# A change to a kernel

A Trainium2 kernel in raw Bass. Each change is traced through the code before it is run; then its result is given, and at the end why.

## The inputs

From the reference program:

~~~python
kernel_name = 'mk_adj_preln_d4_adj_512_17d222'
~~~

The reference program's inputs, by name, type and shape:

~~~text
x: float32 [128, 64, 512]
adj: float32 [128, 64, 64]
nodemask: float32 [128, 64]
L0_gnn_Wqk: float32 [512, 1024]
L0_gnn_Wv: float32 [512, 512]
L1_gnn_Wq_w: float32 [512, 512]
L1_gnn_Wq_b: float32 [512]
L1_gnn_Wk_w: float32 [512, 512]
L1_gnn_Wk_b: float32 [512]
L1_gnn_Wv_w: float32 [512, 512]
L1_gnn_Wv_b: float32 [512]
L2_gnn_Wq: float32 [512, 512]
L2_gnn_bq: float32 [512]
L2_gnn_Wk: float32 [512, 512]
L2_gnn_bk: float32 [512]
L2_gnn_Wv: float32 [512, 512]
L2_gnn_bv: float32 [512]
L2_gnn_Wo: float32 [512, 512]
L2_gnn_bo: float32 [512]
L3_gnn_Wv: float32 [512, 512]
L3_gnn_bv: float32 [512]
L3_gnn_aw: float32 [1024, 1]
L3_gnn_ab: float32 [1]
L3_gnn_Wk: float32 [3, 512, 512]
L3_gnn_bk: float32 [3, 512]
~~~

## The kernel

This version passes the check below. Parts that the changes do not touch are left out, as marked.

~~~python
import numpy as np
import concourse.bass as bass
from concourse import mybir
from contextlib import ExitStack
F = mybir.dt.float32
R = mybir.dt.float32r
ALU = mybir.AluOpType
ACT = mybir.ActivationFunctionType
AX = mybir.AxisListType.X
D = 512
NB = 128
NN = 64
TOK = NB * NN
GT = 512
NG = TOK // GT
EPS = 1e-5
HALF = [slice(0, 64), slice(64, 128)]
class Lane:
    def __init__(self, sem):
        self.sem, self.n, self.q = sem, 0, []
    def __call__(self, f, *waits, sig=True):
        self.q.append((waits, f, self.sem if sig else None, 1))
        if sig:
            self.n += 1
        return (self.sem, self.n)
    def dma(self, dst, src, sem, *waits):
        sem.n += 16
        self.q.append((waits, lambda e: e.dma_start(dst, src), sem.s, 16))
        return (sem.s, sem.n)
    def play(self, eng):
        seen = {}
# ... lines 32 to 38 left out
        for waits, f, sem, k in self.q:
            for w in waits:
# ... lines 41 to 44 left out
            if sem is not None:
                ins.then_inc(sem, k)
# ... lines 47 to 49 left out
class Slot:
    def __init__(self, t):
        self.t, self.rd = t, []
    def claim(self):
        w, self.rd = self.rd, []
        return w
    def release(self, *toks):
        self.rd.extend(toks)
class Ring:
    def __init__(self, ts):
        self.s, self.i = [Slot(t) for t in ts], 0
    def take(self):
        s = self.s[self.i % len(self.s)]
        self.i += 1
        return s
def build(nc, x, adj, nodemask, L0_gnn_Wqk, L0_gnn_Wv, L1_gnn_Wq_w, L1_gnn_Wq_b, L1_gnn_Wk_w, L1_gnn_Wk_b,
# ... lines 66 to 72 left out
    root = ExitStack()
    with root:
        def sem(name):
            return root.enter_context(nc.semaphore(name))
        P, V, A, G, S = (Lane(sem(n)) for n in ("s_pe", "s_dve", "s_act", "s_pool", "s_sp"))
        lanes = [P, V, A, G]
        NAMES = [0]
        def alloc(ctx, shape, dt=F):
            NAMES[0] += 1
            return ctx.enter_context(nc.sbuf_tensor(f"t{NAMES[0]}", shape, dt))
        banks = Ring([root.enter_context(nc.psum_tensor(f"bank{i}", [128, 512], F)) for i in range(8)])
        s_w = [DmaSem(sem(f"s_w{i}")) for i in range(32)]
        s_x = [DmaSem(sem(f"s_x{i}")) for i in range(3)]
        s_o = [DmaSem(sem(f"s_o{i}")) for i in range(3)]
        s_a = [DmaSem(sem(f"s_a{i}")) for i in range(2)]
        wsem = [0]
        def wload(lane, dst, src, *waits):
            wsem[0] += 1
            return lane.dma(dst, src, s_w[(wsem[0] - 1) % 32], *waits)
        def now():
            return [(l.sem, l.n) for l in lanes]
        def fence(dmas):
            w = now() + dmas
# ... lines 96 to 108 stand in the diff
        V(lambda e: e.memset(bones[0:64, 0:64], 1.0), a1)
        V(lambda e: e.memset(bones[64:128, 64:128], 1.0), a1)
        G(lambda e: e.affine_select(out=ident[:], in_=ident[:], compare_op=ALU.not_equal, fill=1.0, base=0,
                                    pattern=[[-1, 128]], channel_multiplier=1), a0)
        consts = [(G.sem, G.n), (V.sem, V.n)]
        def rows(w):
            return w.rearrange("(c p) n -> p c n", p=128)
        def split(hi, lo, src, *waits):
            h = A(lambda e: e.activation(hi, src, ACT.Copy), *waits)
            l = V(lambda e: e.tensor_tensor(lo, src, hi.bitcast(F), ALU.subtract), h, *waits)
            return [h, l]
        def transposed_blocks(src, cc, *waits):
            b = banks.take()
            w = b.claim()
            for r in range(4):
                tok = P(lambda e, r=r, b=b: e.transpose(b.t[:, r * 128:(r + 1) * 128],
                                                        src[:, r, cc * 128:(cc + 1) * 128], ident[:]),
                        w, consts, *waits, sig=(r == 3))
            return b, tok
        def split_transposed(hi, lo, src, *waits):
            toks = []
            for cc in range(4):
                b, tok = transposed_blocks(src, cc, *waits)
# ... lines 132 to 134 left out
        def stats(xs, t, *waits):
            s = st.take()
            a = V(lambda e: e.bn_stats(s.t[:, 0:6], xs[:, t, :]), s.claim(), *waits)
            b = V(lambda e: e.bn_aggr(s.t[:, 6:8], s.t[:, 0:6]), a)
            c = G(lambda e: e.tensor_scalar(s.t[:, 8:9], s.t[:, 7:8], EPS, None, ALU.add), b)
            d = G(lambda e: e.tensor_tensor(s.t[:, 9:10], s.t[:, 8:9], mhalf[:], ALU.pow), c, consts)
# ... lines 141 to 147 stand in the diff
        def ln(hn, xs, *waits):
# ... lines 149 to 155 stand in the diff
                for c in range(4):
                    tok = P(lambda e, c=c, b=b, h=h: e.transpose(b.t[:, c * 128:(c + 1) * 128],
                                                                 h.t[:, c * 128:(c + 1) * 128], ident[:]),
                            w, n, sig=(c == 3))
                h.release(tok)
                bv = b.t[:].rearrange("p (c n) -> p c n", c=4)
                ts = slice(t * 128, (t + 1) * 128)
                hi, lo = hT["hi"][:, :, ts], hT["lo"][:, :, ts]
                a = A(lambda e, hi=hi, bv=bv: e.activation(hi, bv, ACT.Relu), tok, free)
                l = V(lambda e, hi=hi, lo=lo, bv=bv: e.scalar_tensor_tensor(
                    lo, bv, 0.0, hi.bitcast(F), ALU.max, ALU.subtract), a, free)
# ... lines 167 to 175 stand in the diff
            os = slice(oc * 128, (oc + 1) * 128)
            for k in range(4):
                for i, (l, r) in enumerate((("hi", "hi"), ("hi", "lo"), ("lo", "hi"))):
                    tok = P(lambda e, k=k, l=l, r=r, i=i: e.matmul(
                        b.t[:], W[l][:, k, os], hT[r][:, k, :], start=(k == 0 and i == 0), stop=(k == 3 and i == 2)),
                        w, *waits, sig=(k == 3 and i == 2))
            return b, tok
        def gemm(hT, t, W, *waits, more=None):
            b = banks.take()
            w = b.claim()
            ts = slice(t * 128, (t + 1) * 128)
            todo = [(hT[l][:, k, ts], W[r][:, k, :]) for k in range(4)
                    for l, r in (("hi", "hi"), ("hi", "lo"), ("lo", "hi"))]
            late = None
            if more:
                pairs, late = more
                todo += pairs
            for i, (l, r) in enumerate(todo):
                tok = P(lambda e, i=i, l=l, r=r: e.matmul(b.t[:], l, r, start=(i == 0), stop=(i == len(todo) - 1)),
                        w, *waits, late if i >= 12 else None, sig=(i == len(todo) - 1))
            return b, tok
        def pair(ctx, n=4, w=512):
            return {"hi": alloc(ctx, [128, n, w], R), "lo": alloc(ctx, [128, n, w], R)}
        def adj_load(i, ab, g, *waits):
            for a in range(2):
                tok = S.dma(ab[HALF[a], :, HALF[a]], adj_v[g, a], s_a[i], *waits)
            return tok
        def adj_T(ab, atc, wait, free):
            b = banks.take()
            w = b.claim()
            for t in range(4):
                tok = P(lambda e, t=t: e.transpose(b.t[:, t * 128:(t + 1) * 128], ab[:, t, :], ident[:]),
                        w, wait, consts, sig=(t == 3))
            bv = b.t[:].rearrange("p (t n) -> p t n", t=4)
# ... lines 210 to 212 left out
            return tok, o
        MID = [{}, {}]
# ... lines 215 to 221 stand in the diff
            tmp = ExitStack()
            wqk = alloc(tmp, [128, 4, 1024])
# ... lines 224 to 230 stand in the diff
            l_v0 = wload(S, wv0[:], rows(L0_gnn_Wv))
            l_v1 = wload(S, wv1[:], rows(L1_gnn_Wv_w))
# ... lines 233 to 239 left out
            tok = (P.sem, P.n)
            t_mc = V(lambda e, b=b: e.tensor_copy(mcol[:], b.t[:, 0:64]), tok)
            t_bc = V(lambda e, b=b: e.tensor_copy(bcol[:], b.t[:, 64:72]), tok)
# ... lines 243 to 249 stand in the diff
                        tok = P(lambda e, b=b, w=w, col=col, bc=bc, d=d, k=k: e.matmul(
                            b.t[:, 4 + 4 * col + d:5 + 4 * col + d], w[:, k, d * 128:(d + 1) * 128],
# ... lines 252 to 259 stand in the diff
                    o = A(lambda e, b=b, dst=dst, cc=cc: e.activation(dst[:, cc, :], b.t[:], ACT.Copy), tok)
                    b.release(o)
            t_qk = o
            for name, l, r, w in (("m0", qT, kT, t_qk), ("a1", wk1, wq1, [l_q1, l_k1])):
                for dc in range(4):
                    b = banks.take()
                    c = b.claim()
                    for k in range(4):
                        tok = P(lambda e, b=b, l=l, r=r, dc=dc, k=k: e.matmul(
                            b.t[:], l[:, k, dc * 128:(dc + 1) * 128], r[:, k, :], start=(k == 0), stop=(k == 3)),
                            c, w, sig=(k == 3))
# ... lines 271 to 274 left out
            split_transposed(W["v1"]["hi"], W["v1"]["lo"], wv1, l_v1)
            tmp.close()
# ... lines 277 to 283 stand in the diff
            abd = Ring([alloc(pa, [128, 4, 128]) for _ in range(2)])
            atc = Ring([alloc(pa, [128, 4, 64]) for _ in range(2)])
# ... lines 286 to 304 stand in the diff
                i = g % 3
                X[g] = xs.take()
# ... lines 307 to 309 left out
            def ln0(g):
                if g < NG:
                    HS[g] = ln(hn, X[g].t, XT[g])
            def a1_(g):
# ... lines 314 to 317 left out
                ab, ld = AT[g]
                ac = atc.take()
# ... lines 320 to 330 stand in the diff
                        o = A(lambda e, b=b, oc=oc: e.activation(gT[l].t[:, oc, :], b.t[:], ACT.Identity,
                                                                bias=bias[:, oc:oc + 1]), tok, fr)
                    b.release(o)
                    toks.append(o)
                return toks
            def scores(l, left, right, toks):
                b = banks.take()
                w = b.claim()
                for t in range(4):
                    ts = slice(t * 128, (t + 1) * 128)
                    for k in range(4):
                        tok = P(lambda e, t=t, k=k, ts=ts: e.matmul(b.t[:, ts], left[:, k, ts], right[:, k, ts],
                                                                    start=(k == 0), stop=(k == 3)),
# ... lines 344 to 350 stand in the diff
                fr = wbd.claim()
                for h in HALF:
# ... lines 353 to 367 left out
            def a5t(g, r):
                b = banks.take()
# ... lines 370 to 414 stand in the diff
                    hi, lo = vv["hi"][:, t, :], vv["lo"][:, t, :]
                    h = A(lambda e, f=f, hi=hi: e.activation(hi, f.t[:], ACT.Copy), o, list(vfree) if t == 0 else None)
# ... lines 417 to 419 left out
                        after[t]()
                vfree.clear()
# ... lines 422 to 458 stand in the diff
                c = b.claim()
                for t in range(4):
                    for i, p in enumerate((phi, plo)):
                        tok = P(lambda e, t=t, i=i, p=p: e.matmul(b.t[:, 2 * t:2 * t + 2], p[:, t, :], onesr[:],
                                                                  start=(i == 0), stop=(i == 1)),
                                c, pt, t_or, sig=(t == 3 and i == 1))
# ... lines 465 to 481 left out
                return stored
            load(0)
# ... lines 484 to 497 stand in the diff
                    hooks = [lambda: got.update(r=a5w(g, wb)), lambda: got.update(p=a5t(g, got["r"])), lambda: None,
                             lambda: got.update(c=a5p(g, got["p"]))]
                if on1:
                    vt = b3_(g - 1, hooks)
                    pt = b4_(g - 1, gt1)
# ... lines 503 to 516 stand in the diff
            pb = ExitStack()
            W = {n: pair(pb) for n in "qkvo"}
            bqk = alloc(pb, [128, 8])
            bv2, bo2 = alloc(pb, [128, 512]), alloc(pb, [128, 512])
            tmp = ExitStack()
# ... lines 522 to 531 left out
            t_bqk = V(lambda e, b=b: e.tensor_copy(bqk[:], b.t[:, 0:8]), tok)
            b.release(t_bqk)
# ... lines 534 to 540 stand in the diff
            QA, QB = alloc(pb, [128, 4, 512]), alloc(pb, [128, 4, 512])
            KK = alloc(pb, [128, 4, 512])
# ... lines 543 to 554 stand in the diff
            for s in pbd.s:
                zero.append(G(lambda e, s=s: e.memset(s.t[:], 0.0)))
            X, XT, HS, HT, AC, PT, VT = {}, {}, {}, {}, {}, {}, {}
            def load2(g):
                if g >= NG:
                    return
                X[g] = xs.take()
                XT[g] = S.dma(X[g].t[:], mid[0][g], s_x[g % 3], X[g].claim(), MID[0][g])
                a = ac2.take()
                w = a.claim()
# ... lines 565 to 585 stand in the diff
                toks = []
                for m in range(4):
                    b, tok = gemm_T(W["q"], hT2, m, HT[g])
                    bv = b.t[:].rearrange("p (t a n) -> p t a n", t=4, a=2)
# ... lines 590 to 609 left out
            def c5(g, qk):
                res = []
                a2, at = AC[g]
                for t in range(4):
                    b = banks.take()
                    c = b.claim()
                    for m in range(4):
                        for s, q in enumerate((QA, QB)):
                            tok = P(lambda e, b=b, t=t, m=m, s=s, q=q: e.matmul(
                                b.t[:, (2 * m + s) * 64:(2 * m + s + 1) * 64], q[:, m, t * 128:(t + 1) * 128],
                                KK[:, m, t * 128 + s * 64:t * 128 + s * 64 + 64], start=True, stop=True),
# ... lines 621 to 651 stand in the diff
                bs = []
                for half in range(2):
                    b = banks.take()
                    c = b.claim()
                    for i in range(4):
                        tok = P(lambda e, b=b, i=i, half=half: e.transpose(b.t[:, i * 128:(i + 1) * 128],
                                                                           pd.t[:, half * 4 + i, :], ident[:]),
                                c, pn, sig=(i == 3))
# ... lines 660 to 666 left out
            def c4(g):
# ... lines 668 to 670 left out
                for t in range(4):
                    b, tok = gemm(hT2, t, W["v"], HT[g])
                    bv = b.t[:].rearrange("p (m c) -> p m c", m=4)
                    for dst, flip in ((VA, 0), (VB, 1)):
                        dv = dst[:, t, :].rearrange("p (m c) -> p m c", m=4)
                        for a, h in enumerate(HALF):
                            cs = HALF[a ^ flip]
                            o = V(lambda e, bv=bv, dv=dv, h=h, cs=cs: e.tensor_tensor(
                                dv[h, :, cs], bv[h, :, cs], bb[h, :, cs], ALU.add), tok, fr, zero)
# ... lines 680 to 754 stand in the diff
                   wload(S, awb[:], L3_gnn_aw.rearrange("(h d) o -> (o h) d", h=2).partition_broadcast(128)),
# ... lines 756 to 761 left out
            for k in range(4):
                for h in range(2):
# ... lines 764 to 770 stand in the diff
            q = V(lambda e: e.tensor_tensor(cst[:], cst[:], abc[:], ALU.add), q)
            q = V(lambda e: e.tensor_tensor(sc2[:], bkb[:, 0, :], bkb[:, 1, :], ALU.add), q)
# ... lines 773 to 775 left out
            xs = Ring([alloc(pc, [128, 4, 512]) for _ in range(3)])
            hn = Ring([alloc(pc, [128, 512]) for _ in range(4)])
            hT3 = [pair(pc) for _ in range(2)]
# ... lines 779 to 785 stand in the diff
            tfree = [[], []]
            Z = [pair(pc) for _ in range(2)]
            zfree = [[], []]
            yt = Ring([alloc(pc, [128, 512]) for _ in range(2)])
            zero = []
            for s in abd.s:
                zero.append(G(lambda e, s=s: e.memset(s.t[:], 0.0)))
# ... lines 793 to 799 stand in the diff
                X[g] = xs.take()
# ... lines 801 to 836 stand in the diff
                ab.release(pt)
# ... lines 838 to 851 left out
                lr = V(lambda e: e.scalar_tensor_tensor(ec.t[:], zc.t[:], 0.2, zc.t[:], ALU.mult, ALU.max), z, ec.claim())
# ... lines 853 to 877 left out
                    lo = V(lambda e, hh=hh: e.tensor_tensor(T[i]["lo"][hh, :, hh], tt.t[hh, :, :],
                                                            T[i]["hi"][hh, :, hh].bitcast(F), ALU.subtract),
                           hi, m, fr, zero)
# ... lines 881 to 888 left out
            def d234(g):
# ... lines 890 to 895 stand in the diff
                zfree[0] = []
                am = None
                fr = zfree[1]
# ... lines 899 to 921 left out
                X[g].release(o)
# ... lines 923 to 934 stand in the diff
        layers01()
# ... lines 936 to 939 left out
        def _(eng):
# ... lines 941 to 956 left out
def kernel(**inputs):
# ... lines 958 to 963 left out
    for name in _INS:
        a = _np.ascontiguousarray(inputs[name])
        arrays[f"in_{name}"] = a
        args.append(nc.dram_tensor(f"in_{name}", a.shape, _mybir.dt.from_np(a.dtype), kind="ExternalInput").ap())
    args.append(nc.dram_tensor("out_0", (NB, NN, D), F, kind="ExternalOutput").ap())
# ... lines 969 to 971 left out
~~~

## The check

Each version is built for the chip and then run in the instruction-level simulator with its race detector on. The run must end, and the outputs must be finite and agree with the reference within bounds. A version can fail by a data race, a semaphore race, a deadlock, NaN or inf, wrong values, a read of memory that it has not written, or a refusal by the build. The simulator fills memory that was never written with NaN and refuses most reads of bytes that still belong to an earlier tile.

## Change 1, to the kernel above

~~~diff
--- before.py
+++ after.py
@@ -96,13 +96,11 @@
             for l in lanes + [S]:
                 l.q.append(([w], None, None, 0))
         ident = alloc(root, [128, 128])
-        ones = alloc(root, [128, 128])
         bones = alloc(root, [128, 128])
         onesr = alloc(root, [128, 2], R)
         mhalf = alloc(root, [128, 1])
         st = Ring([alloc(root, [128, 12]) for _ in range(8)])
         a0 = G(lambda e: e.memset(ident[:], 0.0))
-        G(lambda e: e.memset(ones[:], 1.0))
         t_or = V(lambda e: e.memset(onesr[:].bitcast(F), 1.0))
         G(lambda e: e.memset(mhalf[:], -0.5))
         a1 = V(lambda e: e.memset(bones[:], 0.0))
@@ -141,7 +139,7 @@
             return s, [b, d]
         def norm(hn, xs, t, s, tok):
             h = hn.take()
-            n = V(lambda e: e.tensor_scalar(h.t[:], xs[:, t, :], s.t[:, 6:7], s.t[:, 9:10], ALU.subtract, ALU.mult),
+            n = G(lambda e: e.tensor_scalar(h.t[:], xs[:, t, :], s.t[:, 6:7], s.t[:, 9:10], ALU.subtract, ALU.mult),
                   h.claim(), tok)
             s.release(n)
             return h, n
@@ -149,7 +147,7 @@
             ss = [stats(xs, t, *waits) for t in range(4)]
             return [norm(hn, xs, t, *ss[t]) for t in range(4)]
         def features(hs, hT, free, t0=0):
-            toks = []
+            toks, ftoks = [], []
             for t, (h, n) in enumerate(hs, t0):
                 b = banks.take()
                 w = b.claim()
@@ -167,9 +165,19 @@
                 b.release(l)
                 toks += [a, l]
                 if "f" in hT:
-                    toks.append(G(lambda e, hi=hi, lo=lo, f=hT["f"][:, :, ts]: e.tensor_tensor(
+                    ftoks.append(G(lambda e, hi=hi, lo=lo, f=hT["f"][:, :, ts]: e.tensor_tensor(
                         f, hi.bitcast(F), lo.bitcast(F), ALU.add), l, free))
-            return toks
+            return toks, ftoks
+        def dot_row(out, h, n, row, junks, *waits):
+            junk = junks.take()
+            d = V(lambda e: e.scalar_tensor_tensor(junk.t[:], h.t[:], 0.0, row, ALU.max, ALU.mult, accum_out=out),
+                  n, junk.claim(), *waits)
+            junk.release(d)
+            h.release(d)
+            return d
+        def row_of(dst, ones, col, k, b):
+            w = G(lambda e: e.tensor_tensor(dst[:], ones[:], col.to_broadcast([128, 128]), ALU.mult), k)
+            return P(lambda e: e.matmul(b, dst[:], ident[:], start=True, stop=True), w, sig=True)
         def gemm_T(W, hT, oc, *waits):
             b = banks.take()
             w = b.claim()
@@ -215,7 +223,8 @@
         def layers01():
             pa = ExitStack()
             W = {n: pair(pa) for n in ("m0", "v0", "a1", "v1")}
-            ccol, ucol = alloc(pa, [128, 4]), alloc(pa, [128, 4])
+            ucol = alloc(pa, [128, 4])
+            crow = alloc(pa, [128, 512])
             s0 = alloc(pa, [128, 1])
             bv1 = alloc(pa, [128, 512])
             mcol = alloc(pa, [128, 64])
@@ -224,7 +233,10 @@
             wv0, wq1, wk1, wv1 = (alloc(tmp, [128, 4, 512]) for _ in range(4))
             qT, kT = alloc(tmp, [128, 4, 512]), alloc(tmp, [128, 4, 512])
             nm, brow = alloc(tmp, [64, 128]), alloc(tmp, [8, 128])
-            bcol, bprod = alloc(tmp, [128, 8]), alloc(tmp, [128, 4])
+            bcol, bprod, ccol = alloc(tmp, [128, 8]), alloc(tmp, [128, 4]), alloc(tmp, [128, 4])
+            cbr = [alloc(tmp, [128, 128]) for _ in range(4)]
+            ones = alloc(tmp, [128, 128])
+            t_one = G(lambda e: e.memset(ones[:], 1.0))
             l_qk = wload(S, wqk[:], rows(L0_gnn_Wqk))
             l_q1 = wload(S, wq1[:], rows(L1_gnn_Wq_w))
             l_k1 = wload(S, wk1[:], rows(L1_gnn_Wk_w))
@@ -243,7 +255,7 @@
             b.release(t_bc)
             t_bp = V(lambda e: e.tensor_tensor(bprod[:], bcol[:, 0:4], bcol[:, 4:8], ALU.mult), t_bc)
             b = banks.take()
-            P(lambda e, b=b: e.matmul(b.t[:, 0:4], ones[:], bprod[:], start=True, stop=True), b.claim(), t_bp)
+            P(lambda e, b=b: e.matmul(b.t[:, 0:4], ones[:], bprod[:], start=True, stop=True), b.claim(), t_bp, t_one)
             for col, (w, bc) in enumerate(((wk1, 0), (wq1, 4))):
                 for d in range(4):
                     for k in range(4):
@@ -252,8 +264,14 @@
                             bcol[:, bc + k:bc + k + 1], start=(k == 0), stop=(k == 3)),
                             l_q1, l_k1, sig=(k == 3))
             V(lambda e, b=b: e.tensor_reduce(s0[:], b.t[:, 0:4], AX, ALU.add), tok)
-            V(lambda e, b=b: e.tensor_copy(ccol[:], b.t[:, 4:8]), tok)
+            t_cc = V(lambda e, b=b: e.tensor_copy(ccol[:], b.t[:, 4:8]), tok)
             b.release(V(lambda e, b=b: e.tensor_copy(ucol[:], b.t[:, 8:12]), tok))
+            b = banks.take()
+            w = b.claim()
+            for k in range(4):
+                tok = row_of(cbr[k], ones, ccol[:, k:k + 1], [t_cc, t_one, w], b.t[:, k * 128:(k + 1) * 128])
+            t_cr = V(lambda e, b=b: e.tensor_copy(crow[:], b.t[:]), tok)
+            b.release(t_cr)
             for dst, half in ((qT, 0), (kT, 1)):
                 for cc in range(4):
                     b, tok = transposed_blocks(wqk[:, :, half * 512:(half + 1) * 512], cc, l_qk)
@@ -277,7 +295,7 @@
             fence([l_bv, l_nm])
             xs = Ring([alloc(pa, [128, 4, 512]) for _ in range(3)])
             hn = Ring([alloc(pa, [128, 512]) for _ in range(4)])
-            hn1 = Ring([alloc(pa, [128, 512]) for _ in range(2)])
+            hn1 = Ring([alloc(pa, [128, 512]) for _ in range(4)])
             hT = [dict(pair(pa), f=alloc(pa, [128, 4, 512])) for _ in range(2)]
             gT = [Slot(alloc(pa, [128, 4, 512])) for _ in range(2)]
             hfree = [[], []]
@@ -286,19 +304,20 @@
             wbd = Slot(alloc(pa, [128, 4, 128]))
             phi, plo = alloc(pa, [128, 4, 128], R), alloc(pa, [128, 4, 128], R)
             pfree = []
-            ex, pm = Slot(alloc(pa, [128, 4, 64])), Slot(alloc(pa, [128, 4, 64]))
+            ex = Slot(alloc(pa, [128, 4, 64]))
             vf = Ring([alloc(pa, [128, 512]) for _ in range(2)])
             vv = pair(pa)
             vfree = []
-            wS, pcol, ecol, rcol = (Slot(alloc(pa, [128, 4])) for _ in range(4))
-            zrow, erow, prow = (alloc(pa, [4, 128]) for _ in range(3))
+            wS, pcol, rcol = (Slot(alloc(pa, [128, 4])) for _ in range(3))
+            ecol = Ring([alloc(pa, [128, 8]) for _ in range(2)])
+            zrow = alloc(pa, [4, 128])
             mrow, srow, rrow = (alloc(pa, [4, 2]) for _ in range(3))
             for tl in (abd.s[0].t, abd.s[1].t, wbd.t):
                 z = G(lambda e, tl=tl: e.memset(tl[:], 0.0))
             for tl in (phi, plo):
                 zz = G(lambda e, tl=tl: e.memset(tl[:].bitcast(F), 0.0))
             zero = [z, zz]
-            X, XT, HS, HT0, HT1, AT = {}, {}, {}, {}, {}, {}
+            X, XT, HS, HT0, HT1, AT, EC = {}, {}, {}, {}, {}, {}, {}
             def load(g):
                 if g >= NG:
                     return
@@ -320,11 +339,13 @@
                 pt, o = adj_T(ab.t, ac.t, ld, ac.claim())
                 ab.release(pt)
                 AT[g] = (ac, o)
-            def g_gemm(l, w, hts, bias):
+            def g_gemm(l, w, hts, bias, half=None):
                 fr = gT[l].claim()
                 toks = []
                 for oc in range(4):
-                    b, tok = gemm_T(w, hT[l], oc, hts)
+                    if oc == 2 and half:
+                        half()
+                    b, tok = gemm_T(w, hT[l], oc, hts[0])
                     if bias is None:
                         o = A(lambda e, b=b, oc=oc: e.activation(gT[l].t[:, oc, :], b.t[:], ACT.Copy), tok, fr)
                     else:
@@ -344,7 +365,7 @@
                                 w, toks, sig=(k == 3 and t == 3))
                 return b, tok
             def a4_(g, gt):
-                b, tok = scores(0, hT[0]["f"], gT[0].t, [gt, HT0[g]])
+                b, tok = scores(0, hT[0]["f"], gT[0].t, [gt, HT0[g][1]])
                 gT[0].release(tok)
                 ac, at = AT[g]
                 bv = b.t[:].rearrange("p (t n) -> p t n", t=4)
@@ -370,45 +391,51 @@
                 tok = P(lambda e: e.transpose(b.t[0:4, 0:128], wS.t[:], ident[:]), b.claim(), r, sig=True)
                 wS.release(tok)
                 w2 = b.t[0:4, 0:128].rearrange("p (a n) -> p a n", a=2)
-                v2 = [u[:].rearrange("p (a n) -> p a n", a=2) for u in (zrow, erow, prow)]
+                z2 = zrow[:].rearrange("p (a n) -> p a n", a=2)
                 bc = [u[:].unsqueeze(2).to_broadcast([4, 2, 64]) for u in (mrow, rrow)]
                 m = V(lambda e: e.tensor_reduce(mrow[:], w2, AX, ALU.max), tok)
-                z = V(lambda e: e.tensor_tensor(v2[0], w2, bc[0], ALU.subtract), m)
+                z = V(lambda e: e.tensor_tensor(z2, w2, bc[0], ALU.subtract), m)
                 b.release(z)
-                ee = A(lambda e: e.activation(erow[:], zrow[:], ACT.Exp), z)
-                s = V(lambda e: e.tensor_reduce(srow[:], v2[1], AX, ALU.add), ee)
+                ee = A(lambda e: e.activation(zrow[:], zrow[:], ACT.Exp), z)
+                s = V(lambda e: e.tensor_reduce(srow[:], z2, AX, ALU.add), ee)
                 q = V(lambda e: e.reciprocal(rrow[:], srow[:]), s)
-                return V(lambda e: e.tensor_tensor(v2[2], v2[1], bc[1], ALU.mult), q)
+                return V(lambda e: e.tensor_tensor(z2, z2, bc[1], ALU.mult), q)
             def a5p(g, p):
                 b = banks.take()
-                tok = P(lambda e: e.transpose(b.t[:, 0:4], prow[:], ident[0:4, 0:4]), b.claim(), p, sig=True)
+                tok = P(lambda e: e.transpose(b.t[:, 0:4], zrow[:], ident[0:4, 0:4]), b.claim(), p, sig=True)
                 o = V(lambda e: e.tensor_copy(pcol.t[:], b.t[:, 0:4]), tok, pcol.claim())
                 b.release(o)
                 return o
             def a3_(g, pc):
                 ss, hs = [], []
-                fr, hfree[1] = hfree[1], []
-                HT1[g] = []
-                for t in range(4):
-                    b, tok = gemm(hT[0], t, W["v0"], HT0[g])
+                EC[g] = ecol.take()
+                w = EC[g].claim()
+                def follow(t):
+                    h, n = norm(hn1, X[g].t, t, *ss[t])
+                    d = dot_row(EC[g].t[:, t:t + 1], h, n, crow[:], vf, w, t_cr)
+                    hs.append((h, n))
+                    return d
+                for t in range(4):
+                    b, tok = gemm(hT[0], t, W["v0"], HT0[g][0])
                     xt = X[g].t[:, t, :]
                     n = V(lambda e, b=b, xt=xt, t=t: e.scalar_tensor_tensor(xt, b.t[:], pcol.t[:, t:t + 1], xt,
                                                                            ALU.mult, ALU.add), tok, pc)
                     b.release(n)
                     ss.append(stats(X[g].t, t, n))
-                    if t >= 2:
-                        HT1[g] += features(hs[t - 2:t - 1], hT[1], fr, t - 2)
                     if t >= 1:
-                        hs.append(norm(hn1, X[g].t, t - 1, *ss[t - 1]))
+                        follow(t - 1)
                 hfree[0].append(tok)
                 pcol.release(n)
-                hs.append(norm(hn1, X[g].t, 3, *ss[3]))
-                return hs, fr
-            def b1_(g, hs, fr):
-                HT1[g] += features(hs[2:], hT[1], fr, 2)
+                d = follow(3)
+                e4 = V(lambda e, s=EC[g]: e.tensor_scalar(s.t[:, 4:8], s.t[:, 0:4], s0[:], None, ALU.add), d, w)
+                EC[g] = (EC[g], e4)
+                return hs
+            def b1_(g, hs):
+                fr, hfree[1] = hfree[1], []
+                HT1[g] = features(hs, hT[1], fr)
             def b3_(g, after):
                 for t in range(4):
-                    b, tok = gemm(hT[1], t, W["v1"], HT1[g])
+                    b, tok = gemm(hT[1], t, W["v1"], HT1[g][0])
                     f = vf.take()
                     o = V(lambda e, b=b, f=f: e.tensor_tensor(f.t[:], b.t[:], bv1[:], ALU.add), tok, f.claim())
                     b.release(o)
@@ -422,37 +449,28 @@
                 hfree[1].append(tok)
                 return l
             def b4_(g, gt):
-                b, tok = scores(1, gT[1].t, hT[1]["f"], [gt, HT1[g]])
+                b, tok = scores(1, gT[1].t, hT[1]["f"], [gt, HT1[g][1]])
                 gT[1].release(tok)
-                b2 = banks.take()
-                c = b2.claim()
-                for t in range(4):
-                    for k in range(4):
-                        tk = P(lambda e, t=t, k=k: e.matmul(b2.t[:, t:t + 1], hT[1]["f"][:, k, t * 128:(t + 1) * 128],
-                                                            ccol[:, k:k + 1], start=(k == 0), stop=(k == 3)),
-                               c, sig=(k == 3 and t == 3))
-                hfree[1].append(tk)
-                ec = V(lambda e: e.tensor_scalar(ecol.t[:], b2.t[:, 0:4], s0[:], None, ALU.add), tk, ecol.claim())
-                b2.release(ec)
+                hfree[1].append(tok)
+                ec_, ec = EC[g]
                 fr = ex.claim()
                 for t in range(4):
                     for h in HALF:
                         o = A(lambda e, t=t, h=h: e.activation(
                             ex.t[h, t, :], b.t[h, t * 128 + h.start:t * 128 + h.stop], ACT.Exp,
-                            bias=ecol.t[h, t:t + 1]), tok, ec, fr)
+                            bias=ec_.t[h, 4 + t:5 + t]), tok, ec, fr)
                 b.release(o)
-                ecol.release(o)
+                ec_.release(o)
                 ac, at = AT[g]
-                m = G(lambda e: e.tensor_tensor(pm.t[:], ex.t[:], ac.t[:], ALU.mult), o, at, pm.claim())
-                ex.release(m)
+                m = G(lambda e: e.tensor_tensor(ex.t[:], ex.t[:], ac.t[:], ALU.mult), o, at)
                 ac.release(m)
                 for h in HALF:
-                    hi = A(lambda e, h=h: e.activation(phi[h, :, h], pm.t[h, :, :], ACT.Copy), m, list(pfree), zero)
+                    hi = A(lambda e, h=h: e.activation(phi[h, :, h], ex.t[h, :, :], ACT.Copy), m, list(pfree), zero)
                 for h in HALF:
-                    lo = V(lambda e, h=h: e.tensor_tensor(plo[h, :, h], pm.t[h, :, :], phi[h, :, h].bitcast(F),
+                    lo = V(lambda e, h=h: e.tensor_tensor(plo[h, :, h], ex.t[h, :, :], phi[h, :, h].bitcast(F),
                                                           ALU.subtract), hi, m, list(pfree), zero)
                 pfree.clear()
-                pm.release(lo)
+                ex.release(lo)
                 return [hi, lo]
             def b5_(g, pt, vt):
                 b = banks.take()
@@ -484,14 +502,17 @@
             load(1)
             ln0(0)
             a1_(0)
+            hs = None
             for g in range(NG + 1):
                 on0, on1 = g < NG, g >= 1
                 if on0:
-                    gt0 = g_gemm(0, W["m0"], HT0[g], None)
-                if g >= 1:
+                    gt0 = g_gemm(0, W["m0"], HT0[g], None, (lambda: b1_(g - 1, hs)) if on1 else None)
+                else:
+                    b1_(g - 1, hs)
+                if on1:
                     load(g + 1)
-                if on1:
                     gt1 = g_gemm(1, W["a1"], HT1[g - 1], ucol)
+                ln0(g + 1)
                 hooks, got = [], {}
                 if on0:
                     wb = a4_(g, gt0)
@@ -503,14 +524,11 @@
                 else:
                     for h in hooks:
                         h()
-                ln0(g + 1)
                 if on0:
-                    hs, fr = a3_(g, got["c"])
+                    hs = a3_(g, got["c"])
                 a1_(g + 1)
                 if on1:
                     MID[0][g - 1] = b5_(g - 1, pt, vt)
-                if on0:
-                    b1_(g, hs, fr)
             fence(list(MID[0].values()))
             pa.close()
         def layer2():
@@ -534,7 +552,7 @@
             tmp.close()
             fence(l_bv)
             xs = Ring([alloc(pb, [128, 4, 512]) for _ in range(3)])
-            hn = Ring([alloc(pb, [128, 512]) for _ in range(2)])
+            hn = Ring([alloc(pb, [128, 512]) for _ in range(4)])
             hT2 = pair(pb)
             h2free = []
             ac2 = Ring([alloc(pb, [128, 4, 64]) for _ in range(2)])
@@ -543,12 +561,11 @@
             qfree = []
             VA, VB = alloc(pb, [128, 4, 512]), alloc(pb, [128, 4, 512])
             va_free = []
-            zt = Ring([alloc(pb, [128, 512]) for _ in range(2)])
+            zt = Ring([alloc(pb, [128, 512]) for _ in range(4)])
             pbd = Ring([alloc(pb, [128, 8, 128]) for _ in range(4)])
             ptc = Ring([alloc(pb, [128, 8, 64]) for _ in range(4)])
-            cT = pair(pb)
-            cfree = []
-            sm = Ring([alloc(pb, [128, 24]) for _ in range(2)])
+            cT = Ring([pair(pb, 4, 128) for _ in range(3)])
+            sm = Ring([alloc(pb, [128, 24]) for _ in range(4)])
             zero = []
             for tl in (QA, QB, VA, VB):
                 zero.append(V(lambda e, tl=tl: e.memset(tl[:], 0.0)))
@@ -565,21 +582,17 @@
                 for h in range(2):
                     tok = S.dma(a.t[HALF[h], :, :], adj_v[g, h], s_a[g % 2], w)
                 AC[g] = (a, tok)
+            def c0(g):
+                if g >= NG:
+                    return
+                HS[g] = ln(hn, X[g].t, XT[g])
             def c1(g):
                 if g >= NG:
                     return
-                fr = list(h2free)
+                HT[g], _ = features(HS[g], hT2, list(h2free))
                 h2free.clear()
-                toks, norms = [], []
-                ss = [stats(X[g].t, t, XT[g]) for t in range(4)]
-                for t0 in (0, 2):
-                    hs = [norm(hn, X[g].t, t, *ss[t]) for t in (t0, t0 + 1)]
-                    norms.append(hs[1][1])
-                    sub = {n: hT2[n][:, :, t0 * 128:(t0 + 2) * 128] for n in ("hi", "lo")}
-                    toks += features(hs, sub, fr)
-                HT[g] = toks
                 XT[g] = G(lambda e: e.tensor_tensor(X[g].t[:], X[g].t[:], bo2[:].unsqueeze(1).to_broadcast([128, 4, 512]),
-                                                    ALU.add), norms, XT[g])
+                                                    ALU.add), [n for _, n in HS[g]], XT[g])
             def c2(g):
                 fr = list(qfree)
                 qfree.clear()
@@ -621,31 +634,34 @@
                                 c, qk, sig=(m == 3 and s == 1))
                     res.append((b, tok))
                 qfree.append(tok)
-                outs = []
+                outs, half = [], []
+                def bc(s8, c0, h=slice(0, 128)):
+                    return s8.t[h, c0:c0 + 8].unsqueeze(2).to_broadcast([h.stop - h.start, 8, 64])
                 for t, (b, tok) in enumerate(res):
-                    z, pd, s8, pt = zt.take(), pbd.take(), sm.take(), ptc.take()
+                    z, s8 = zt.take(), sm.take()
                     b3 = b.t[:].rearrange("p (s n) -> p s n", s=8)
                     z3 = z.t[:].rearrange("p (s n) -> p s n", s=8)
-                    def bc(c0, h=slice(0, 128), s8=s8):
-                        return s8.t[h, c0:c0 + 8].unsqueeze(2).to_broadcast([h.stop - h.start, 8, 64])
                     zz = V(lambda e, b3=b3, z3=z3, t=t: e.tensor_tensor(
                         z3, b3, a2.t[:, t, :].unsqueeze(1).to_broadcast([128, 8, 64]), ALU.mult), tok, at, z.claim())
                     b.release(zz)
                     mx = V(lambda e, z3=z3, s8=s8: e.tensor_reduce(s8.t[:, 0:8], z3, AX, ALU.max), zz, s8.claim())
-                    sb = G(lambda e, z3=z3, bc=bc: e.tensor_tensor(z3, z3, bc(0), ALU.subtract), mx)
+                    sb = G(lambda e, z3=z3, s8=s8: e.tensor_tensor(z3, z3, bc(s8, 0), ALU.subtract), mx)
                     ee = A(lambda e, z=z: e.activation(z.t[:], z.t[:], ACT.Exp, scale=0.25), sb)
+                    half.append((z, z3, s8, ee))
+                a2.release(zz)
+                for z, z3, s8, ee in half:
+                    pd, pt = pbd.take(), ptc.take()
                     su = V(lambda e, z3=z3, s8=s8: e.tensor_reduce(s8.t[:, 8:16], z3, AX, ALU.add), ee)
                     rc = V(lambda e, s8=s8: e.reciprocal(s8.t[:, 16:24], s8.t[:, 8:16]), su)
                     w = pd.claim()
                     for h in HALF:
-                        pn = G(lambda e, pd=pd, z3=z3, bc=bc, h=h: e.tensor_tensor(
-                            pd.t[h, :, h], z3[h, :, :], bc(16, h), ALU.mult), rc, w, zero)
+                        G.q.append(([(G.sem, G.n)] if h.start else [], None, None, 0))
+                        pn = G(lambda e, pd=pd, z3=z3, s8=s8, h=h: e.tensor_tensor(
+                            pd.t[h, :, h], z3[h, :, :], bc(s8, 16, h), ALU.mult), rc, w, zero)
                     G.q.append(([pn], None, None, 0))
                     z.release(pn)
                     s8.release(pn)
                     outs.append((pd, pn, pt))
-                    if t == 3:
-                        a2.release(zz)
                 return outs
             def c6(pd, pn, pt):
                 w = pt.claim()
@@ -680,75 +696,81 @@
                     b.release(o)
                 h2free.append(tok)
                 return o
-            def c7(g, pts, vt):
-                fr = list(cfree)
-                cfree.clear()
-                toks = []
-                for t, (pt, po) in enumerate(pts):
-                    b = banks.take()
-                    c = b.claim()
-                    for m in range(4):
-                        for s, v in enumerate((VA, VB)):
-                            tok = P(lambda e, b=b, t=t, m=m, s=s, v=v, pt=pt: e.matmul(
-                                b.t[:, (2 * m + s) * 64:(2 * m + s + 1) * 64], v[:, t, m * 128:(m + 1) * 128],
-                                pt.t[:, 2 * m + s, :], start=True, stop=True), c, vt, po, sig=(m == 3 and s == 1))
-                    pt.release(tok)
-                    bv = b.t[:].rearrange("p (m n) -> p m n", m=4)
-                    pieces = [(slice(0, 64), slice(0, 128), slice(0, 128)),
-                              (slice(64, 128), slice(0, 64), slice(64, 128)),
-                              (slice(64, 128), slice(64, 128), slice(0, 64))]
-                    for h, d, s in pieces:
-                        hi = cT["hi"][h, :, t * 128 + d.start:t * 128 + d.stop]
-                        a = A(lambda e, hi=hi, bv=bv, h=h, s=s: e.activation(hi, bv[h, :, s], ACT.Copy), tok, fr)
-                    for h, d, s in pieces:
-                        hi = cT["hi"][h, :, t * 128 + d.start:t * 128 + d.stop]
-                        lo = cT["lo"][h, :, t * 128 + d.start:t * 128 + d.stop]
-                        o = V(lambda e, hi=hi, lo=lo, bv=bv, h=h, s=s: e.tensor_tensor(lo, bv[h, :, s], hi.bitcast(F),
-                                                                                      ALU.subtract), a, fr)
-                    b.release(o)
-                    toks += [a, o]
+            def c7(t, pt, po, vt):
+                ct = cT.take()
+                fr = ct.claim()
+                b = banks.take()
+                c = b.claim()
+                for m in range(4):
+                    for s, v in enumerate((VA, VB)):
+                        tok = P(lambda e, m=m, s=s, v=v: e.matmul(
+                            b.t[:, (2 * m + s) * 64:(2 * m + s + 1) * 64], v[:, t, m * 128:(m + 1) * 128],
+                            pt.t[:, 2 * m + s, :], start=True, stop=True), c, vt, po, sig=(m == 3 and s == 1))
+                pt.release(tok)
+                bv = b.t[:].rearrange("p (m n) -> p m n", m=4)
+                pieces = [(slice(0, 64), slice(0, 128), slice(0, 128)),
+                          (slice(64, 128), slice(0, 64), slice(64, 128)),
+                          (slice(64, 128), slice(64, 128), slice(0, 64))]
+                for h, d, s in pieces:
+                    a = A(lambda e, h=h, d=d, s=s: e.activation(ct.t["hi"][h, :, d], bv[h, :, s], ACT.Copy), tok, fr)
+                for h, d, s in pieces:
+                    o = V(lambda e, h=h, d=d, s=s: e.tensor_tensor(ct.t["lo"][h, :, d], bv[h, :, s],
+                                                                   ct.t["hi"][h, :, d].bitcast(F), ALU.subtract), a, fr)
+                b.release(o)
+                return ct, [a, o], tok
+            def c8(g, t, ct, ready):
+                b, tok = gemm(ct.t, 0, W["o"], ready)
+                ct.release(tok)
+                xt = X[g].t[:, t, :]
+                n = V(lambda e: e.tensor_tensor(xt, b.t[:], xt, ALU.add), tok, XT[g])
+                b.release(n)
+                return n
+            def c78(g, pts, vt):
+                cts = []
+                for t in range(6):
+                    if t < 4:
+                        ct, ready, tok = c7(t, *pts[t], vt)
+                        cts.append((ct, ready))
+                    if t >= 2:
+                        n = c8(g, t - 2, *cts[t - 2])
                 va_free.append(tok)
-                return toks
-            def c8(g, ct):
-                for t in range(4):
-                    b, tok = gemm(cT, t, W["o"], ct)
-                    xt = X[g].t[:, t, :]
-                    n = V(lambda e, b=b, xt=xt: e.tensor_tensor(xt, b.t[:], xt, ALU.add), tok, XT[g])
-                    b.release(n)
-                cfree.append(tok)
                 MID[1][g] = S.dma(mid[1][g], X[g].t[:], s_o[g % 3], n)
                 X[g].release(MID[1][g])
             load2(0)
             load2(1)
+            c0(0)
             c1(0)
             pend = None
             for g in range(NG + 1):
                 if g < NG:
                     qk = c2(g)
+                    if g >= 1:
+                        load2(g + 1)
+                    sc = c5(g, qk)
+                c0(g + 1)
                 if g >= 1:
-                    load2(g + 1)
-                    ct = c7(g - 1, *pend)
+                    c78(g - 1, *pend)
                 if g < NG:
-                    sc = c5(g, qk)
                     vt = c4(g)
-                if g >= 1:
-                    c8(g - 1, ct)
+                c1(g + 1)
                 if g < NG:
                     pts = [(s[2], c6(*s)) for s in sc]
                     pend = (pts, vt)
-                c1(g + 1)
             fence(list(MID[1].values()))
             pb.close()
         def layer3():
             pc = ExitStack()
             W = [pair(pc) for _ in range(3)]
-            acol = {"hi": alloc(pc, [128, 4, 2], R), "lo": alloc(pc, [128, 4, 2], R)}
+            arow = alloc(pc, [128, 2, 512])
+            ones = alloc(pc, [128, 128])
+            t_one = G(lambda e: e.memset(ones[:], 1.0))
             cst = alloc(pc, [128, 1])
             bsum = alloc(pc, [128, 512])
             tmp = ExitStack()
             wst = [alloc(tmp, [128, 4, 512]) for _ in range(4)]
             awb = alloc(tmp, [128, 2, 512])
             bvb, bkb, sc1 = alloc(tmp, [128, 512]), alloc(tmp, [128, 3, 512]), alloc(tmp, [128, 512])
+            abr = [alloc(tmp, [128, 128]) for _ in range(8)]
             sc2, abc, af = alloc(tmp, [128, 512]), alloc(tmp, [128, 1]), alloc(tmp, [128, 4, 2])
             l_w = [wload(S, wst[i][:], rows(L3_gnn_Wk[i])) for i in range(3)]
             l_v = [wload(S, wst[3][:], rows(L3_gnn_Wv)),
@@ -764,7 +786,13 @@
                     m = V(lambda e, k=k, h=h: e.tensor_tensor(sc1[:], wst[3][:, k, :], awb[:, h, :], ALU.mult),
                           l_v, (V.sem, V.n))
                     m = V(lambda e, k=k, h=h: e.tensor_reduce(af[:, k, h:h + 1], sc1[:], AX, ALU.add), m)
-            split(acol["hi"][:], acol["lo"][:], af[:], m)
+            for h in range(2):
+                b = banks.take()
+                w = b.claim()
+                for k in range(4):
+                    tok = row_of(abr[k + 4 * h], ones, af[:, k, h:h + 1], [m, t_one, w], b.t[:, k * 128:(k + 1) * 128])
+                t_ar = V(lambda e, b=b, h=h: e.tensor_copy(arow[:, h, :], b.t[:]), tok)
+                b.release(t_ar)
             q = V(lambda e: e.tensor_tensor(sc2[:], awb[:, 0, :], awb[:, 1, :], ALU.add), l_v)
             q = V(lambda e: e.tensor_tensor(sc1[:], sc2[:], bvb[:], ALU.mult), q)
             q = V(lambda e: e.tensor_reduce(cst[:], sc1[:], AX, ALU.add), q)
@@ -779,7 +807,7 @@
             h3free = [[], []]
             abd = Ring([alloc(pc, [128, 4, 128]) for _ in range(2)])
             atc = Ring([alloc(pc, [128, 4, 64]) for _ in range(2)])
-            scol, sib = Slot(alloc(pc, [128, 4, 2])), Slot(alloc(pc, [128, 4, 128]))
+            scol, sib = Ring([alloc(pc, [128, 4, 2]) for _ in range(2)]), Slot(alloc(pc, [128, 4, 128]))
             zc, ec, al = (Slot(alloc(pc, [128, 4, 64])) for _ in range(3))
             rs, tt = Slot(alloc(pc, [128, 4, 64])), Slot(alloc(pc, [128, 4, 64]))
             T = [{"hi": alloc(pc, [128, 4, 128], R), "lo": alloc(pc, [128, 4, 128], R)} for _ in range(2)]
@@ -793,7 +821,7 @@
             for tl in T:
                 for n in ("hi", "lo"):
                     zero.append(V(lambda e, tl=tl, n=n: e.memset(tl[n][:].bitcast(F), 0.0)))
-            X, XT, HT, AB, TT = {}, {}, {}, {}, {}
+            X, XT, HS, HT, AB, SC, TT = {}, {}, {}, {}, {}, {}, {}
             def load3(g):
                 if g >= NG:
                     return
@@ -801,36 +829,30 @@
                 XT[g] = S.dma(X[g].t[:], mid[1][g], s_x[g % 3], X[g].claim(), MID[1][g])
                 ab = abd.take()
                 AB[g] = (ab, adj_load(g % 2, ab.t, g, ab.claim(), zero))
+            def d0(g):
+                if g >= NG:
+                    return
+                HS[g] = ln(hn, X[g].t, XT[g])
+                sc = scol.take()
+                w = sc.claim()
+                for t, (h, n) in enumerate(HS[g]):
+                    for c in range(2):
+                        d = dot_row(sc.t[:, t, c:c + 1], h, n, arow[:, c, :], yt, w, t_ar)
+                SC[g] = (sc, V(lambda e: e.tensor_scalar(sc.t[:, :, 0], sc.t[:, :, 0], cst[:], None, ALU.add), d))
             def d1(g):
                 if g >= NG:
                     return
                 i = g % 2
                 fr = h3free[i]
                 h3free[i] = []
-                HT[g] = features(ln(hn, X[g].t, XT[g]), hT3[i], fr)
+                HT[g], _ = features(HS[g], hT3[i], fr)
             def dT(g):
                 if g >= NG:
                     return
-                i = g % 2
-                h = hT3[i]
-                b = banks.take()
-                c = b.claim()
-                for t in range(4):
-                    ts = slice(t * 128, (t + 1) * 128)
-                    for n, (k, l, r) in enumerate((k, l, r) for k in range(4)
-                                                  for l, r in (("hi", "hi"), ("hi", "lo"), ("lo", "hi"))):
-                        tok = P(lambda e, b=b, t=t, ts=ts, k=k, l=l, r=r, n=n: e.matmul(
-                            b.t[:, 2 * t:2 * t + 2], h[l][:, k, ts], acol[r][:, k, :], start=(n == 0), stop=(n == 11)),
-                            c, HT[g], sig=(n == 11 and t == 3))
-                h3free[i].append(tok)
-                b2 = b.t[:, 0:8].rearrange("p (t c) -> p t c", c=2)
-                w = scol.claim()
-                V(lambda e: e.tensor_scalar(scol.t[:, :, 0], b2[:, :, 0], cst[:], None, ALU.add), tok, w)
-                sj = V(lambda e: e.tensor_copy(scol.t[:, :, 1], b2[:, :, 1]), tok, w)
-                b.release(sj)
+                scol, sj = SC[g]
                 sb = G(lambda e: e.tensor_tensor(sib.t[:], ones[:].unsqueeze(1).to_broadcast([128, 4, 128]),
                                                  scol.t[:, :, 1:2].to_broadcast([128, 4, 128]), ALU.mult),
-                       sj, sib.claim(), consts)
+                       sj, sib.claim(), t_one)
                 ab, ld = AB[g]
                 ac = atc.take()
                 pt, at = adj_T(ab.t, ac.t, ld, ac.claim())
@@ -890,6 +912,7 @@
                 i = g % 2
                 fr = zfree[0]
                 z2 = []
+                d0(g + 1)
                 for t in range(4):
                     b, tok = gemm(hT3[i], t, W[2], HT[g])
                     z2.append(zsplit(0, b, t, tok, fr))
@@ -923,12 +946,12 @@
                 return o
             load3(0)
             load3(1)
+            d0(0)
             d1(0)
             dN(0, dT(0))
             last = []
             for g in range(NG):
-                if g >= 1:
-                    load3(g + 1)
+                load3(g + 2)
                 last.append(d234(g))
             S.q.append(([last], None, None, 0))
             pc.close()
~~~

### Trace

1. Hunks in order.
 - Root drops `ones`.
 - `norm` moves from V to G.
 - `features` returns `toks, ftoks`; `dot_row` and `row_of` are new.
 - layers01: `ccol` moves to tmp, and `crow`, `cbr` and a tmp `ones` appear. `hn1` grows to 4, `pm/erow/prow` go, `ecol` becomes a ring of 2 × [128,8], and `g_gemm` gains `half`. `a3_`, `b1_`, `b4_` and the main loop are rearranged.
 - layer2: `hn`, `zt` and `sm` go to 4, `cT` becomes a ring of 3 × [128,4,128] pairs, `c0` and `c78` are new, `c5` is split in two loops, and the order changes.
 - layer3: `arow`, `ones` and `abr` replace `acol`. `scol` becomes a ring of 2, `d0` is new, `dT` loses its `acol` matmuls, and `load3(g + 2)` replaces `load3(g + 1)`.

2. Does layers01 fit?
 - Root: 512+512+8+4+384 = 1420.
 - `pa` before tmp: 65536+16+2048+4+2048+256 = 69908, total 71328.
 - Then xs 24576, hn 8192, hn1 8192, hT 49152, gT 16384: 177824.
 - Then abd 4096, atc 2048, wbd 2048, phi/plo 4096, ex 1024, vf 4096, vv 16384: 211616.
 - Small slots 48, ecol 64, zrow 512, three rows 24: 212264.
 - The Trainium skill's SBUF page gives about 208 KiB, so about 550 bytes remain. Rounding each small tensor up to 32 bytes adds 344, which still fits. The fit is narrow but holds.

3. Layer2 space: 1420 + 65536 + 32 + 4096 + 24576 + 8192 + 16384 + 2048 + 24576 + 16384 + 8192 + 16384 + 8192 + 12288 + 384 = 208684. That is about 4,100 below the limit. Layer3 without tmp is near 181 thousand bytes, which is ample.

4. `norm` on G: its operands `h.t`, `xs` and `s.t` are all SBUF, so no PSUM rule is touched. The wait list `tok = [b, d]` covers the V write of column 6 and the G pow of column 9. Could a V write to X overtake a G read? In `a3_` the in-place V add waits on a gemm that waits `HT0[g][0]`, whose every token follows its own norm. In `c1` the G add waits `[n for _, n in HS[g]]`, and `c8` waits `XT[g]`. Both orders are closed.

5. `row_of`: `dst[p, j] = col[p]`, and matmul gives `dst.T @ ident`, so every output row holds c[n]. With k = 0..3 the columns are 0–127 up to 384–511, matching feature index k·128+p. Each matmul has `start=True` on disjoint columns, and nothing accumulates afterwards, so cleared bits do no harm. The bank claim `w` sits on G's wait, and P waits G's token. `cbr` has four buffers and `abr[k + 4 * h]` eight, so none is rewritten. The last `m` covers all of `af`.

6. `dot_row` computes sum(max(h,0)·row) along the free dimension into [128,1] fp32. Tokens stay on partitions, as in the removed matmul outputs. The junk slot waits its claim, and `h` is released by both V and the later transpose. Whether `accum_out` sums is the natural reading; no printed line contradicts it.

7. `hn1` of 4: `a3_(0)` takes slots 0–3. Iteration 1 calls `b1_(0, hs)` at `oc == 2`, which releases them before `a3_(1)` claims. At g = NG the else branch calls `b1_(NG-1, hs)`. `hfree[1]` holds the b3 gemm and then the scores token, both appended before the next `b1_`. Scores waits `ftoks`, so G's reads of hi and lo are also behind it.

8. `ecol`: `a3_(0)` uses slot 0 and `b4_(0)` releases it in iteration 1. `e4` waits d, which is later on V than the s0 and column writes. The A bias reads column 4+t after `ec`.

9. In-place `zrow`: could the next group overwrite it before P's transpose in `a5p` reads it? The next write waits `m`, which waits a later PE transpose of wS. The Trainium skill's TensorE page says MATMULs complete in program order, so the earlier read is over. In-place `ex`: G waits `o, at`; hi and lo wait `m`; the next A write waits `lo`, which waited `hi`.

10. Tuple users: `hts[0]`, `HT0[g][0]`, `HT0[g][1]`, `HT1[g-1]` and `HT[g], _` all match. The `a1_` body is left out; storing the pair whole fits those uses.

11. Layer2 order at g = 1: c2(1), load2(2), c5(1), c0(2), c78(0), c4(1), c1(2), c6. `c5(1)` takes `ptc` slots still in use by group 0, but the claim is in `c6`, after c78(0) releases them. `zt`, `sm` and four `pbd` are claimed in `c5`; zt and sm were released in c5(0), while the pbd release lies in the unseen lines of c6, already run. `c4(1)` follows `va_free.append(tok)`, so VA and VB are guarded.

12. `c78`: t=0,1,2 take cT slots 0,1,2; t=2 also runs c8(0), releasing slot 0; t=3 claims slot 0; t=4,5 run c8(2) and c8(3). `tok` stays at t=3's PE token. `n` is the last V add, so the store follows all four. Late binding in `c5` is safe: `bc` takes `s8` as an argument and the lambdas hold defaults.

13. Banks: c5 holds four of eight and releases each in the first loop. `half()` runs between two finished gemms. No claim precedes its matching release. Every token waited on is already emitted, so no wait cycle arises.

14. `load3(g + 2)`: at g = 0, X slot 2 is fresh. The abd slot 0 claim needs dT(0)'s `ab.release(pt)`, made before the loop. At g = 1, X slot 0 was released by d234(0), and abd slot 1 by dT(1), which the unseen part of d234(0) must issue for d234(1) to work. Each reused DMA semaphore is drained first through the consumer's wait. `load3` returns for g ≥ NG.

15. `d0(g + 1)` opens d234(g): hn slots were released by features of group g in d1(g). Its yt claim waits earlier output users, already emitted. The `scol` release lies in left-out lines; `dT` binds the slot locally, which suits a release there. `ones` is covered by `t_one`.

16. Weighing: no fault follows from the printed lines. The riskiest new access is the reuse of `zrow` under P's read, closed by `m` waiting the later `tok` on PE. The next risk is the tight space of layers01, which sums below the limit. The unseen `scol` uses and `accum_out` leave some doubt. The forecast is a pass.

Verdict before the run: it passes the check (chance of passing: 83 in 100).

### Result

The version passed the check.

## Why change 1 passed

A near version failed with a data race:

~~~text
RaceCondition: Serialization hazard (Pool instruction with Q7 core 4 reading SBUF partitions 64-79 then Pool instruction with Q7 core 0 reading SBUF partitions 64-79): the earlier instruction is Pool instruction #631 and engine Pool is only synchronized with Pool instructions through #628 when the current instruction issues; two Q7 cores both reading, or both writing, the same 16 SBUF partitions at the same time can corrupt data and hang the Pool engine (seen on trn2 hardware). Make the Pool engine wait for the earlier instruction's completion before it issues the current one.
Earlier instruction:
[cut]
~~~

From that version to this one:

~~~diff
--- before.py
+++ after.py
@@ -656,4 +656,5 @@
                     w = pd.claim()
                     for h in HALF:
+                        G.q.append(([(G.sem, G.n)] if h.start else [], None, None, 0))
                         pn = G(lambda e, pd=pd, z3=z3, s8=s8, h=h: e.tensor_tensor(
                             pd.t[h, :, h], z3[h, :, :], bc(s8, 16, h), ALU.mult), rc, w, zero)
~~~

The easiest place to break is the second loop of `c5`. The first loop now queues four full-height Pool subtracts, `sb`, before any normalising multiply. The first multiply waits `rc`, whose chain through `su` and `ee` reaches only the first group's `sb`.

The near version's message fits: Pool is synchronized through #628 while #631 is the unfinished reader. Likely these are the first and fourth subtracts, since 628 to 631 is four instructions.

The deciding rule comes from the message, with the settled core counting. Two Q7 cores must not both read, or both write, the same 16 partitions at once, and cores count from the operand's start partition. In a subtract starting at 0, core 4 reads partitions 64-79. In the `h.start` = 64 multiply, core 0 reads them. The `h.start` = 0 multiply keeps the same core on the same partitions.

The added `G.q.append(([(G.sem, G.n)] if h.start else [], None, None, 0))` makes Pool wait for everything it has signalled before the upper-half multiply. The retained `G.q.append(([pn], None, None, 0))` guards what follows it. In the kernel before the change, each group's subtract was directly followed by its own multiplies, so `rc` already covered it.

The trace in hindsight. The verdict was right, but no step reached the real risk: Pool's cores are never traced, and step 16 names `zrow` as the riskiest access. Step 11 examined the split `c5` only for slots, and step 12 only for late binding; neither asked what the added Pool wait protects. The space sums recount correctly: 212264 with about 550 bytes left, 208684 with about 4,100 left, and about 181 thousand for layer3. Steps 10, 11, 14 and 15 leaned partly on left-out lines, and step 6 on the natural reading of `accum_out`. The pass settles those doubts for the simulator; a chip run is not run.

To carry over. When a loop is split so that several full-height Pool instructions queue before a Pool instruction starting at partition 64, check that a wait covers the last of them, not just the one that produced the data.
